# A change to a kernel

A Trainium2 kernel in Tile for eight cores. Each change is traced through the code before it is run; then its result is given, and at the end why.

## The inputs

From the reference program:

~~~python
kernel_name = 'mk_seq_postln_d1_jaxref_r4_ce4fcf'
_drawn_inputs = setup_float32
def setup_float32(seed: int=0):
    np.random.seed(seed)
    _w = jnp.asarray
    def _L0_attn_setup():
        import jax, jax.numpy as jnp
        import numpy as np
        B, N, D = (2, 512, 256)
        H, FD, HD = (16, 16, 64)
        ENC = 128
        EPS = 1e-12
        RD = 4.0
        RRD = 2.0
        R2 = float(np.sqrt(2.0))
        def taylor_exp(x):
            x2 = (x[..., :, None] * x[..., None, :]).reshape(*x.shape[:-1], FD * FD) / R2
            return jnp.concatenate([jnp.ones_like(x[..., :1]), x / RRD, x2 / RD], axis=-1)
        key = jax.random.key(0)
        ks = jax.random.split(key, 7)
        s = 1.0 / np.sqrt(D)
        x = jax.random.normal(ks[0], (B, N, D), dtype=jnp.float32)
        Wq = jax.random.normal(ks[1], (H * FD, D), dtype=jnp.float32) * s
        Wk = jax.random.normal(ks[2], (H * FD, D), dtype=jnp.float32) * s
        Wv = jax.random.normal(ks[3], (H * HD, D), dtype=jnp.float32) * s
        Wk_enc = jax.random.normal(ks[4], (H * FD, D), dtype=jnp.float32) * s
        Wv_enc = jax.random.normal(ks[5], (H * HD, D), dtype=jnp.float32) * s
        Wout = jax.random.normal(ks[6], (D, H * HD), dtype=jnp.float32) * s
        return {'x': x, 'Wq': Wq, 'Wk': Wk, 'Wv': Wv, 'Wk_enc': Wk_enc, 'Wv_enc': Wv_enc, 'Wout': Wout}
    _L0_attn_in = _L0_attn_setup()
    def _L0_ffn_setup():
        import jax, jax.numpy as jnp
        import numpy as np
        E, H, I = (8, 256, 1024)
        B, S = (4, 512)
        key = jax.random.key(0)
        k0, k1, k2, k3 = jax.random.split(key, 4)
        s = 0.02
        return {'hidden_states': jax.random.normal(k0, (B, S, H), dtype=jnp.float32), 'w1': jax.random.normal(k1, (E, H, I), dtype=jnp.float32) * s, 'b1': jnp.zeros((E, I), dtype=jnp.float32), 'w2': jax.random.normal(k2, (E, I, H), dtype=jnp.float32) * s, 'b2': jnp.zeros((E, H), dtype=jnp.float32), 'wr': jax.random.normal(k3, (H, E), dtype=jnp.float32) * s, 'br': jnp.zeros((E,), dtype=jnp.float32)}
    _L0_ffn_in = _L0_ffn_setup()
    _d = {'L0_attn_x': _L0_attn_in['x'], 'L0_attn_Wq': _L0_attn_in['Wq'], 'L0_attn_Wk': _L0_attn_in['Wk'], 'L0_attn_Wv': _L0_attn_in['Wv'], 'L0_attn_Wk_enc': _L0_attn_in['Wk_enc'], 'L0_attn_Wv_enc': _L0_attn_in['Wv_enc'], 'L0_attn_Wout': _L0_attn_in['Wout'], 'L0_ffn_w1': _L0_ffn_in['w1'], 'L0_ffn_b1': _L0_ffn_in['b1'], 'L0_ffn_w2': _L0_ffn_in['w2'], 'L0_ffn_b2': _L0_ffn_in['b2'], 'L0_ffn_wr': _L0_ffn_in['wr'], 'L0_ffn_br': _L0_ffn_in['br']}
    _x0 = _d['L0_attn_x']
    _d['L0_attn_x'] = jax.random.normal(jax.random.fold_in(jax.random.key(0), 1), (8, 512, 256), dtype=_x0.dtype)
    del _x0
    return _d
def setup_float32(seed=0):
    import zlib
    import numpy as np
    out = dict(_drawn_inputs(seed))
    spreads = {'L0_ffn_b1': (0.0, 0.409), 'L0_ffn_b2': (0.0, 0.1), 'L0_ffn_br': (0.0, 0.1)}
    factors = {}
    for name, (base, spread) in spreads.items():
        noise = np.random.default_rng([zlib.crc32(name.encode()), seed]).standard_normal(out[name].shape)
        drawn = base * np.exp(spread * noise) if base else spread * noise
        out[name] = jnp.asarray(drawn.astype(out[name].dtype))
    for name, factor in factors.items():
        out[name] = (out[name] * factor).astype(out[name].dtype)
    return out
def setup_inputs():
    return {k: jnp.asarray(v).astype(jnp.bfloat16) for k, v in setup_float32(0).items()}
~~~

## The kernel

This version passes the check below.

~~~python
from collections import deque
import concourse.bass as bass
from concourse import mybir
from concourse.masks import make_identity
from concourse.replica_groups import PhysicalAddress, get_dma_mask_from_physical, logical_to_physical_core_id
DT = mybir.dt
AF = mybir.ActivationFunctionType
ALU = mybir.AluOpType
BF = DT.bfloat16
F32 = DT.float32
AX = mybir.AxisListType
P = 128
NT = 4
D = 256
H = 16
HD = 64
E = 8
I = 1024
def input_shard_spec():
    return {"L0_attn_x": (("core_a", "core_b", "hbm"), None, None)}
def kernel(tc, ins, outs):
    nc = tc.nc
    out = outs[0]
    from contextlib import ExitStack
    with ExitStack() as st:
        cp = st.enter_context(tc.tile_pool(name="const", bufs=1))
        wk = st.enter_context(tc.tile_pool(name="work", bufs=2))
        body(tc, nc, ins, out, cp, wk)
def body(tc, nc, ins, out, cp, wk):
    ET = mybir.EngineType
    pid = nc.sync.partition_id()
    with tc.manual_schedule(engines={ET.PE}):
        with tc.tile_pool(name="psum", bufs=1, space=bass.MemoryType.PSUM) as ps:
            ctx = attention(tc, nc, ins, cp, wk, ps)
    with tc.manual_schedule(engines={ET.PE, ET.DVE, ET.Activation, ET.Pool}):
        with tc.tile_pool(name="psum2", bufs=1, space=bass.MemoryType.PSUM) as ps:
            with tc.collective(replica_groups=[list(range(8))], shared_outs=[ctx["every"][:]], sems=NT) as cc:
                mine = ffn(tc, nc, cc, cp, wk, ps, **ctx)
    write(tc, nc, pid, out, mine, ctx["every"])
def attention(tc, nc, ins, cp, wk, ps):
    V, S, G, T = nc.vector, nc.scalar, nc.gpsimd, nc.tensor
    x_d = ins["L0_attn_x"]
    g = lambda n: ins["L0_" + n][:]
    def ct(shape, dt, name):
        return cp.tile(shape, dt, name=name)
    uid = [0]
    def psS(dt=F32, shape=None):
        uid[0] += 1
        return ps.tile(shape or [P, 1024], dt, name=f"S{uid[0]}", tag="S", bufs=2)
    def psY(dt=F32, shape=None):
        uid[0] += 1
        return ps.tile(shape or [P, 512], dt, name=f"Y{uid[0]}", tag="Y", bufs=3)
    def psM(dt=F32, shape=None):
        uid[0] += 1
        return ps.tile(shape or [P, 512], dt, name=f"M{uid[0]}", tag="M", bufs=1)
    warm = ct([P, 512], BF, "warm")
    wsc = ct([P, 8], F32, "wsc")
    def keep_warm(n, w=512):
        p_ = psY()
        for _ in range(n):
            T.matmul(p_[:, 0:w], lhsT=warm[:, 0:P], rhs=warm[:, 0:w], start=True, stop=True, skip_group_check=True)
    V.memset(warm[:], 0.0)
    hm4 = ct([P, 4], F32, "hm4")
    hm = ct([P, 8], F32, "hm")
    V.memset(hm[:], 1.0)
    G.affine_select(hm[:], hm[:], pattern=[[-16, 8]], compare_op=ALU.is_ge, fill=0.0, base=0, channel_multiplier=1)
    G.affine_select(hm[:], hm[:], pattern=[[16, 8]], compare_op=ALU.is_ge, fill=0.0, base=15, channel_multiplier=-1)
    V.tensor_tensor(hm4[:], hm[:, 0:4], hm[:, 4:8], ALU.add)
    ident = ct([P, P], BF, "ident")
    make_identity(nc, ident[:])
    ones = ct([P, 512], BF, "ones")
    V.memset(ones[:], 1.0)
    tris = ct([P, P], BF, "tris")
    G.affine_select(tris[:], ones[:, 0:P], pattern=[[1, P]], compare_op=ALU.is_ge, fill=0.0, base=-1, channel_multiplier=-1)
    mhalf = ct([P, 1], F32, "mhalf")
    V.memset(mhalf[:], -0.5)
    iota_h = ct([P, 512], DT.float16, "iota_h")
    G.iota(iota_h[:], pattern=[[1, 512]], base=1, channel_multiplier=0, allow_small_or_imprecise_dtypes=True)
    iota8 = ct([P, E], DT.uint32, "iota8")
    S.activation(wsc[:], warm[:, 0:8], AF.Gelu)
    xT = ct([P, 2, 512], BF, "xT")
    wqT = ct([P, 2, D], BF, "wqT")
    wkT = ct([P, 2, D], BF, "wkT")
    wkeT = ct([P, 2, D], BF, "wkeT")
    wvT = ct([P, 2, 1024], BF, "wvT")
    wveT = ct([P, 2, 1024], BF, "wveT")
    WO = ct([P, 8, 272], BF, "WO")
    for d_, s_ in ((xT, x_d[0]), (wqT, g("attn_Wq")), (wkT, g("attn_Wk")), (wkeT, g("attn_Wk_enc")),
                   (wveT, g("attn_Wv_enc")), (wvT, g("attn_Wv")), (WO[:, :, 0:256], g("attn_Wout"))):
        nc.sync.dma_start_transpose(out=d_[:, :, :], in_=s_)
    wr = ct([P, 2, E], BF, "wr")
    nc.sync.dma_start(out=wr[:], in_=g("ffn_wr").rearrange("(t p) e -> p t e", p=P))
    br_p = ct([P, E], BF, "br_p")
    G.memset(br_p[:], 0.0)
    nc.sync.dma_start(out=br_p[0:1, :], in_=g("ffn_br").rearrange("(o e) -> o e", o=1))
    b1 = ct([P, I], BF, "b1")
    G.memset(b1[:], 0.0)
    b2 = ct([E, D], BF, "b2")
    nc.sync.dma_start(out=b1[0:E, :], in_=g("ffn_b1"))
    nc.sync.dma_start(out=b2[:], in_=g("ffn_b2"))
    wo = ct([P, 2, 1024], BF, "wo")
    nc.sync.dma_start(out=wo[:], in_=g("attn_Wout").rearrange("(t p) d -> p t d", p=P))
    w1 = [ct([P, 2, I], BF, f"w1_{e}") for e in range(E)]
    w2 = [ct([P, 8, D], BF, f"w2_{e}") for e in range(E)]
    for e in range(E):
        nc.sync.dma_start(out=w1[e][:], in_=g("ffn_w1")[e].rearrange("(k p) i -> p k i", p=P))
        nc.sync.dma_start(out=w2[e][:], in_=g("ffn_w2")[e].rearrange("(k p) d -> p k d", p=P))
    keep_warm(7)
    qf = ct([P, 2, 512], BF, "qf")
    kT = ct([P, 2, 512], BF, "kT")
    keT = ct([P, 2, P], BF, "keT")
    qm = [wk.tile([P, 4, 512], BF, name=f"qm{t}", tag="qm") for t in range(2)]
    def proj_qk(w_, t, n_):
        p_ = psY()
        for dk in range(2):
            T.matmul(p_[:, 0:n_], lhsT=w_[:, dk, t * P:(t + 1) * P], rhs=xT[:, dk, 0:n_], start=dk == 0, stop=dk == 1)
        return p_[:, 0:n_]
    def mask_q(t):
        for h in range(4):
            V.tensor_scalar(qm[t][:, h, :], qf[:, t, :], hm4[:, h:h + 1], None, ALU.mult)
    qp = [proj_qk(wqT, t, 512) for t in range(2)]
    V.tensor_copy(qf[:, 0, :], qp[0])
    S.copy(qf[:, 1, :], qp[1])
    mask_q(0)
    for t in range(2):
        S.copy(kT[:, t, :], proj_qk(wkT, t, 512))
    for t in range(2):
        S.copy(keT[:, t, :], proj_qk(wkeT, t, P))
    V.tensor_scalar(iota8[:], iota_h[:, 0:E], -1.0, None, ALU.add)
    vt = [ct([P, H, 65], BF, f"v{m}") for m in range(5)]
    for m in range(5):
        G.memset(vt[m][:, :, 64:65], 1.0)
    def v_half(m, hf):
        def f():
            p_ = psY()
            w_, tt = (wveT, 0) if m == 0 else (wvT, m - 1)
            for dk in range(2):
                T.matmul(p_[:], lhsT=xT[:, dk, tt * P:(tt + 1) * P], rhs=w_[:, dk, hf * 512:(hf + 1) * 512],
                         start=dk == 0, stop=dk == 1)
            (V.tensor_copy if hf else S.copy)(vt[m][:, 8 * hf:8 * hf + 8, 0:64], p_[:].rearrange("p (h e) -> p h e", e=64))
        return f
    every = ct([P, 8, NT, D], BF, "every")
    G.memset(every[:], 0.0)
    IW = ct([P, 2, 264], BF, "IW")
    lc = ct([P, 2, E], F32, "lc")
    G.memset(IW[:], 0.0)
    for dk in range(2):
        G.tensor_copy(IW[:, dk, dk * P:(dk + 1) * P], ident[:])
        G.tensor_copy(IW[:, dk, 256:264], wr[:, dk, :])
    b2T = ct([P, 2, E], F32, "b2T")
    b1T = ct([P, 8, E], F32, "b1T")
    def prep():
        p_ = psM()
        for k in range(8):
            for dk in range(2):
                T.matmul(p_[:, k * E:(k + 1) * E], lhsT=wo[:, dk, k * P:(k + 1) * P], rhs=wr[:, dk, :], start=dk == 0, stop=dk == 1)
        for dk in range(2):
            T.matmul(p_[:, 64:72], lhsT=ones[:, 0:P], rhs=wr[:, dk, :], start=dk == 0, stop=dk == 1)
        T.matmul(p_[:, 72:80], lhsT=ones[:, 0:P], rhs=br_p[:], start=True, stop=True)
        for m in range(8):
            T.matmul(p_[:, 128 + m * E:128 + (m + 1) * E], lhsT=b1[:, m * P:(m + 1) * P], rhs=ident[:, 0:E], start=True, stop=True)
        for m in range(2):
            T.matmul(p_[:, 192 + m * E:192 + (m + 1) * E], lhsT=b2[:, m * P:(m + 1) * P], rhs=ident[0:E, 0:E], start=True, stop=True)
        V.tensor_copy(WO[:, :, 256:264], p_[:, 0:64].rearrange("p (k e) -> p k e", e=E))
        V.tensor_copy(lc[:], p_[:, 64:80].rearrange("p (k e) -> p k e", e=E))
        V.tensor_copy(b1T[:], p_[:, 128:192].rearrange("p (k e) -> p k e", e=E))
        V.tensor_copy(b2T[:], p_[:, 192:208].rearrange("p (k e) -> p k e", e=E))
    yn = [wk.tile([P, 1024], BF, name=f"yn{j}", tag="yn", bufs=2) for j in range(NT)]
    yes = [ct([P, 2, 512], BF, f"ye{i_}") for i_ in range(2)]
    for y_ in yes:
        G.memset(y_[:], 0.0)
    x1b = ct([P, NT, D], BF, "x1b")
    oh = ct([P, NT, 2, E], BF, "oh")
    gate = ct([P, NT], F32, "gate")
    dl = ct([P, NT], F32, "dl")
    ORDER = (1, 2, 3, 0)
    fill = deque()
    Atiles, R, N = {}, {}, {}
    NA = 14
    def do_fill(budget):
        while fill and budget > 0:
            c_, f_ = fill.popleft()
            if f_ is not None:
                f_()
            budget -= c_
    def score_unit(j, t, m):
        s_ = psS()
        k_ = keT[:, t, :] if m == 0 else kT[:, t, (m - 1) * P:m * P]
        for q_ in range(2):
            rows = slice(64 * q_, 64 * q_ + 64)
            T.matmul(s_[:, q_ * 512:(q_ + 1) * 512], lhsT=k_[rows], rhs=qm[t][rows, :, j * P:(j + 1) * P],
                     start=True, stop=True)
        uid[0] += 1
        a_ = wk.tile([P, 8, P], BF, name=f"A{uid[0]}", tag="A", bufs=NA)
        S.activation(a_[:], s_[:].rearrange("p (h n) -> p h n", n=P), AF.Square, bias=1.0, scale=0.25)
        V.tensor_scalar(a_[:], a_[:], 1.0, None, ALU.add)
        if m == j + 1:
            G.affine_select(a_[:], a_[:], pattern=[[0, 8], [1, P]], compare_op=ALU.is_ge, fill=0.0, base=0, channel_multiplier=-1)
        Atiles[(j, t, m)] = a_
    def av_group(j, t, half):
        y_ = psY()
        yv = y_[:, 0:260].rearrange("p (h e) -> p h e", e=65)
        h0 = t * 8 + half * 4
        def head(i_):
            def f():
                for m in range(j + 2):
                    T.matmul(yv[:, i_, :], lhsT=Atiles[(j, t, m)][:, half * 4 + i_, :], rhs=vt[m][:, h0 + i_, :],
                             start=m == 0, stop=m == j + 1, skip_group_check=True)
            return f
        items = [(33 * (j + 2), head(i_)) for i_ in range(4)]
        def norm():
            z_ = wk.tile([P, 4], F32, name=f"z{j}_{t}_{half}", tag="z", bufs=4)
            V.tensor_scalar(z_[:], yv[:, :, 64], 2e-12, None, ALU.add)
            V.reciprocal(z_[:], z_[:])
            V.tensor_tensor(yn[j][:, h0 * 64:(h0 + 4) * 64].rearrange("p (h e) -> p h e", e=64), yv[:, :, 0:64],
                            z_[:].unsqueeze(2).broadcast_to([P, 4, 64]), ALU.mult)
        return items + [(0, norm)]
    def post(j):
        yT = wk.tile([P, 8, P], BF, name=f"yT{j}", tag="yT", bufs=2)
        st_ = wk.tile([P, 6], F32, name=f"st{j}", tag="st", bufs=2)
        mv = wk.tile([P, 2], F32, name=f"mv{j}", tag="mv", bufs=2)
        rs = wk.tile([P, 1], F32, name=f"rs{j}", tag="rs", bufs=2)
        nm = wk.tile([P, 1], F32, name=f"nm{j}", tag="nm", bufs=2)
        lg = wk.tile([P, E], F32, name=f"lg{j}", tag="lg", bufs=2)
        l2 = wk.tile([P, E], F32, name=f"l2{j}", tag="l2", bufs=2)
        mx = wk.tile([P, 8], F32, name=f"mx{j}", tag="mx", bufs=2)
        mi = wk.tile([P, 8], DT.uint32, name=f"mi{j}", tag="mi", bufs=2)
        c = {}
        def tr(t):
            def f():
                t_ = psY(BF, [P, 1024]) if j not in ORDER[-2:] else psS(BF, [P, 2048])
                for k in range(4):
                    T.transpose(t_[:, k * P:(k + 1) * P], yn[j][:, (4 * t + k) * P:(4 * t + k + 1) * P], ident[:])
                (S.copy if j in ORDER[-2:] else V.tensor_copy)(yT[:, 4 * t:4 * t + 4, :], t_[:, 0:512].rearrange("p (a b) -> p a b", b=P))
            return f
        def proj(t):
            def f():
                if t == 0:
                    c["r"] = psM() if j != ORDER[-1] else psY()
                r_ = c["r"]
                if t == 0:
                    for dk in range(2):
                        T.matmul(r_[:, 0:264], lhsT=xT[:, dk, j * P:(j + 1) * P], rhs=IW[:, dk, :], start=dk == 0, stop=False)
                for k in range(4 * t, 4 * t + 4):
                    T.matmul(r_[:, 0:264], lhsT=yT[:, k, :], rhs=WO[:, k, 0:264], start=False, stop=k == 7)
            return f
        def stats():
            r_ = c["r"]
            V.bn_stats(st_[:], r_[:, 0:256])
            V.bn_aggr(mv[:], st_[:])
            V.tensor_scalar(rs[:], mv[:, 1:2], 1e-5, None, ALU.add)
            G.tensor_tensor(rs[:], rs[:], mhalf[:], ALU.pow)
            V.tensor_scalar(l2[:], lc[:, 0, :], mv[:, 0:1], None, ALU.mult)
            V.tensor_tensor(lg[:], r_[:, 256:264], l2[:], ALU.subtract)
        def route():
            r_ = c["r"]
            V.scalar_tensor_tensor(lg[:], lg[:], rs[:, 0:1], lc[:, 1, :], ALU.mult, ALU.add)
            V.scalar_tensor_tensor(nm[:], mv[:, 0:1], -1.0, rs[:], ALU.mult, ALU.mult)
            V.max(mx[:], lg[:])
            V.max_index(mi[:], mx[:], lg[:])
            V.tensor_tensor(oh[:, j, 0, :], iota8[:], mi[:, 0:1].broadcast_to([P, E]), ALU.is_equal)
            V.tensor_tensor(oh[:, j, 1, :], iota8[:], mi[:, 0:1].broadcast_to([P, E]), ALU.is_gt)
            V.tensor_tensor(dl[:, j:j + 1], mx[:, 0:1], mx[:, 1:2], ALU.subtract)
            S.activation(x1b[:, j, :], r_[:, 0:256], AF.Identity, scale=rs[:, 0:1], bias=nm[:, 0:1])
        return [(264, tr(0)), (264, tr(1))], [(810, proj(0)), (540, proj(1))], [(0, stats), (0, route)]
    for m, hf in ((0, 0), (1, 0), (2, 0), (0, 1), (1, 1), (2, 1)):
        fill.append((530, v_half(m, hf)))
    n_unit = 0
    ready, done, later = [], [], deque()
    for j in ORDER:
        for t in range(2):
            for m in [j + 1, *range(1, j + 1), 0]:
                score_unit(j, t, m)
                if n_unit == 0:
                    mask_q(1)
                n_unit += 1
                if n_unit > 3:
                    do_fill(800)
                for group in ready:
                    fill.extend(group)
                    if later:
                        fill.extend(later.popleft())
                if ready:
                    later.extend(done)
                    done = []
                ready = []
            ready = [av_group(j, t, half) for half in range(2)]
            if (j, t) == (ORDER[0], 0):
                fill.append((950, prep))
            if j == ORDER[0]:
                for hf in range(2):
                    fill.append((530, v_half(3 + t, hf)))
        if j == ORDER[-2]:
            last2 = post(j)
        elif j != ORDER[-1]:
            done = post(j)
    for stage in later:
        fill.extend(stage)
    do_fill(1e9)
    with tc.manual_schedule(engines={mybir.EngineType.DVE, mybir.EngineType.Activation}):
        val, cnf, meta = tail(tc, nc, ct, psY, ready, last2, post(ORDER[-1]), keep_warm, ORDER, oh, ones, warm, tris)
    return dict(yes=yes, x1b=x1b, oh=oh, gate=gate, dl=dl, val=val, cnf=cnf, meta=meta, iota_h=iota_h,
                ident=ident, ones=ones, warm=warm, w1=w1, w2=w2, b1=b1, b1T=b1T, b2T=b2T, mhalf=mhalf, every=every, NA=NA)
def tail(tc, nc, ct, psY, ready, post3, post0, keep_warm, ORDER, oh, ones, warm, tris):
    V, T = nc.vector, nc.tensor
    tr3, proj3, (stats3, route3) = post3
    tr0, proj0, (stats0, route0) = post0
    run = lambda *fs: [f() for _, f in fs]
    run(*tr3)
    for group in ready:
        run(*group)
    run(*proj3, tr0[0], tr0[1], proj0[0], proj0[1], stats3, route3, stats0, route0)
    keep_warm(8)
    rk = psY()
    cn = psY()
    T.matmul(rk[:, 0:32], lhsT=ones[:, 0:P], rhs=warm[:, 0:32], start=True, stop=False, skip_group_check=True)
    for jj in range(NT):
        j = ORDER[jj]
        for k in range(jj + 1, NT):
            T.matmul(rk[:, ORDER[k] * E:(ORDER[k] + 1) * E], lhsT=ones[:, 0:P], rhs=oh[:, j, 0, :], start=False,
                     stop=False, skip_group_check=True)
        T.matmul(cn[:, 0:16], lhsT=ones[:, 0:P], rhs=oh[:, j, :, :], start=jj == 0, stop=jj == NT - 1)
        T.matmul(rk[:, j * E:(j + 1) * E], lhsT=tris[:], rhs=oh[:, j, 0, :], start=False, stop=jj == NT - 1,
                 skip_group_check=True)
    meta = ct([1, 16], DT.int32, "meta")
    cnf = ct([P, 8], F32, "cnf")
    val = ct([P, NT, E], F32, "val")
    V.tensor_scalar(meta[:, 0:8], cn[0:1, 0:8], 1.0, None, ALU.max)
    V.tensor_copy(meta[:, 8:16], cn[0:1, 8:16])
    V.scalar_tensor_tensor(val[:], rk[:, 0:32].rearrange("p (j e) -> p j e", e=E), 1.0, oh[:, :, 0, :], ALU.add, ALU.mult)
    V.tensor_copy(cnf[:], cn[:, 8:16])
    keep_warm(4)
    return val, cnf, meta
def ffn(tc, nc, cc, cp, wk, ps, yes, x1b, oh, gate, dl, val, cnf, meta, iota_h, ident, ones, warm, w1, w2, b1, b1T,
        b2T, mhalf, every, NA):
    V, S, G, T = nc.vector, nc.scalar, nc.gpsimd, nc.tensor
    uid = [0]
    def ct(shape, dt, name):
        return cp.tile(shape, dt, name=name)
    def psU(dt=F32, shape=None):
        uid[0] += 1
        return ps.tile(shape or [P, 2, 512], dt, name=f"U{uid[0]}", tag="U", bufs=2)
    def psX(dt=F32, shape=None):
        uid[0] += 1
        return ps.tile(shape or [P, 2, 512], dt, name=f"X{uid[0]}", tag="X", bufs=1)
    def psD(dt=F32, shape=None):
        uid[0] += 1
        return ps.tile(shape or [P, 512], dt, name=f"D{uid[0]}", tag="D", bufs=2)
    def counts(eng):
        key = str(eng.engine)[-4:].replace(".", "_")
        cs = [eng.alloc_register(f"cs{i_}_{key}") for i_ in range(3)]
        for r_, v_ in zip(cs, (1, 512, 2)):
            eng.reg_mov(r_, v_)
        r = [eng.alloc_register(f"cnt{i_}_{key}") for i_ in range(E)]
        eng.load(r, meta[0:1, 0:E])
        return cs, r
    def shapes(eng, cs, r, base, pair, step=None):
        one, w_, two = cs
        step = step or one
        d2 = (w_, two) if pair else (one, one)
        sh = [eng.shape_register(base + e) for e in range(E)]
        for h_ in range(2):
            eng.move_shape(sh[4 * h_:4 * h_ + 4], [[(step, r[4 * h_ + e]), d2, (one, one), (one, one)] for e in range(4)])
        return sh
    def offsets(eng):
        ro = [eng.alloc_register(f"off{i_}_{eng.engine.name}") for i_ in range(E)]
        eng.load(ro, meta[0:1, E:2 * E])
        return [eng.snap(x_, min_val=0, max_val=512) for x_ in ro]
    cs_v, r_v = counts(V)
    sh_v1 = shapes(V, cs_v, r_v, 0, False)
    cs_p, r_p = counts(T)
    sh_pe = shapes(T, cs_p, r_p, 0, False)
    zero_p = T.alloc_register("zero_p")
    T.reg_mov(zero_p, 0)
    sh_pe0 = shapes(T, cs_p, r_p, E, False, zero_p)
    cs_a, r_a = counts(S)
    sh_a = shapes(S, cs_a, r_a, 0, True)
    sh_a1 = shapes(S, cs_a, r_a, E, False)
    def at(shape, name):
        return wk.tile(shape, BF, name=name, tag="A", bufs=NA)
    xes, hts, pes = {}, {}, {}
    pt2 = [at([P, 2, 512], f"PT{s}") for s in range(2)]
    PT = [pt2[s // 2][:, s % 2] for s in range(NT)]
    ysT = ct([P, 2, 1024], BF, "ysT")
    pm2 = [at([P, 2, 512], f"Pm{j}") for j in range(2)]
    Pm = [pm2[j // 2][:, j % 2] for j in range(NT)]
    sl8 = ct([P, NT, E], F32, "sl8")
    slot = ct([P, NT], F32, "slot")
    gt = ct([P, NT], F32, "gt")
    def pbuild(e):
        pe_ = wk.tile([P, NT, 512], BF, name=f"pe{e}", tag="pe", bufs=2)
        for j in range(NT):
            V.tensor_scalar(pe_[:, j, :].shape_from_register(sh_v1[e]), iota_h[:].shape_from_register(sh_v1[e]),
                            val[:, j, e:e + 1], None, ALU.is_equal)
        pes[e] = pe_
    def disp(e):
        s_ = psX()
        xes[e] = xe = wk.tile([P, 2, 512], BF, name=f"xe{e}", tag="xe", bufs=2)
        def mm(k, j):
            return lambda: T.matmul(s_[:, k, :].shape_from_register(sh_pe[e]), lhsT=x1b[:, j, k * P:(k + 1) * P],
                                    rhs=pes[e][:, j, :].shape_from_register(sh_pe[e]), start=j == 0, stop=j == NT - 1)
        def evac():
            V.tensor_copy(xe[:].shape_from_register(sh_v2[e]), s_[:].shape_from_register(sh_v2[e]))
        return [mm(k, j) for k in range(2) for j in range(NT)], evac
    def up(e, mp):
        if mp == 0:
            hts[e] = wk.tile([P, 8, 512], BF, name=f"ht{e}", tag="big", bufs=2)
        paired = mp % 2 == (e == E - 1)
        u_ = psU()
        mms = []
        for i_ in range(2):
            m = 2 * mp + i_
            o_ = u_[:, i_, :].shape_from_register(sh_pe[e])
            if paired:
                mms.append(lambda o_=o_, m=m: T.matmul(
                    o_, lhsT=b1[:, m * P:(m + 1) * P], rhs=ident[:, e:e + 1].broadcast_to([P, 512]).shape_from_register(sh_pe0[e]),
                    start=True, stop=False))
            for k in range(2):
                mms.append(lambda o_=o_, m=m, k=k: T.matmul(
                    o_, lhsT=w1[e][:, k, m * P:(m + 1) * P], rhs=xes[e][:, k, :].shape_from_register(sh_pe[e]),
                    start=not paired and k == 0, stop=k == 1))
        def gelu():
            if not paired:
                for i_ in range(2):
                    m = 2 * mp + i_
                    S.activation(hts[e][:, m, :].shape_from_register(sh_a1[e]), u_[:, i_, :].shape_from_register(sh_a1[e]), AF.Gelu,
                                 bias=b1T[:, m, e:e + 1])
                return
            S.activation(hts[e][:, 2 * mp:2 * mp + 2, :].shape_from_register(sh_a[e]), u_[:].shape_from_register(sh_a[e]), AF.Gelu)
        return mms, gelu
    def down(e):
        ye = yes[e % 2]
        halves = []
        for m2 in range(2):
            def half(m2=m2):
                p_ = psD()
                o_ = p_[:].shape_from_register(sh_pe[e])
                mms = [lambda k=k: T.matmul(o_, lhsT=w2[e][:, k, m2 * P:(m2 + 1) * P],
                                            rhs=hts[e][:, k, :].shape_from_register(sh_pe[e]), start=k == 0, stop=k == 7)
                       for k in range(8)]
                def evac():
                    V.tensor_scalar(ye[:, m2, :].shape_from_register(sh_v1[e]), p_[:].shape_from_register(sh_v1[e]),
                                    b2T[:, m2, e:e + 1], None, ALU.add)
                    if e >= E - 3:
                        V.tensor_copy(ysT[:, m2, bass.ds(o_dve[e], 512)], ye[:, m2, :])
                    elif m2:
                        G.tensor_copy(ysT[:, :, bass.ds(o_pool[e], 512)], ye[:])
                return mms, evac
            halves.append(half)
        return halves
    def slots():
        V.tensor_tensor(sl8[:], oh[:, :, 0, :], cnf[:].unsqueeze(1).broadcast_to([P, NT, E]), ALU.mult)
        V.tensor_tensor(sl8[:], sl8[:], val[:], ALU.add)
        V.tensor_reduce(slot[:], sl8[:], AX.X, ALU.add)
        V.tensor_scalar(gate[:], gt[:], 0.5, 0.5, ALU.mult, ALU.add)
    def pm_build(j):
        (G if j < 2 else V).tensor_scalar(Pm[j], iota_h[:], slot[:, j:j + 1], gate[:, j:j + 1], ALU.is_equal, ALU.mult)
    def pt_build(s):
        t_ = psX(BF, [P, 2048])
        for j in range(NT):
            T.transpose(t_[:, j * P:(j + 1) * P], Pm[j][:, s * P:(s + 1) * P], ident[:])
        V.tensor_copy(PT[s], t_[:, 0:512])
    S.activation(gt[:], dl[:], AF.Tanh, scale=0.5)
    pbuild(0)
    sh_v2 = shapes(V, cs_v, r_v, E, True)
    mms, evac = disp(0)
    for f in mms:
        f()
    pbuild(1)
    evac()
    o_pool = offsets(G)
    o_dve = offsets(V)
    for e in range(E):
        dn = down(e - 1) if e else []
        dmm, devac = disp(e + 1) if e + 1 < E else ([], None)
        for mp in range(4):
            umm, gelu = up(e, mp)
            for f in umm:
                f()
            gelu()
            if mp < 2:
                for f in dmm[4 * mp:4 * mp + 4]:
                    f()
            if dn:
                if mp % 2 == 0:
                    dq, yevac = dn[mp // 2]()
                for f in dq[4 * (mp % 2):4 * (mp % 2) + 4]:
                    f()
            if mp == 0 and e + 2 < E:
                pbuild(e + 2)
            if mp == 1:
                if devac:
                    devac()
                if e == 0:
                    slots()
                if dn:
                    yevac()
            if mp == 2 and 3 <= e <= 6:
                pt_build(e - 3)
            if mp == 3 and dn:
                yevac()
        if e in (0, 1):
            pm_build(e)
        if e in (1, 2):
            pm_build(e + 1)
    S.activation(gt[:, 0:1], gt[:, 0:1], AF.Sqrt)
    pst = [psU()[:, 0, 0:256], psU()[:, 0, 0:256], psX()[:, 0, 0:256]]
    for half in down(E - 1):
        mms, evac = half()
        for f in mms:
            f()
        evac()
    for j in range(NT - 1):
        T.matmul(pst[j], lhsT=ident[:], rhs=x1b[:, j, :], start=True, stop=False)
    ys = at([P, NT, D], "ys")
    ts_ = [psD(BF, [P, 1024]) for _ in range(2)]
    for dk in range(2):
        for s in range(NT):
            T.transpose(ts_[s // 2][:, (s % 2) * 256 + dk * P:(s % 2) * 256 + (dk + 1) * P], ysT[:, dk, s * P:(s + 1) * P], ident[:])
    for h_ in range(2):
        (V.tensor_copy if h_ == 0 else S.copy)(ys[:, 2 * h_:2 * h_ + 2, :], ts_[h_][:, 0:512].rearrange("p (s d) -> p s d", d=D))
    mine = [at([P, D], f"mine{j}") for j in range(NT)]
    pst.append(psD()[:, 0:256])
    for j in range(NT):
        for s in range(NT):
            T.matmul(pst[j], lhsT=PT[s][:, j * P:(j + 1) * P], rhs=ys[:, s, :], start=j == NT - 1 and s == 0, stop=s == NT - 1 and j < NT - 1)
    T.matmul(pst[NT - 1], lhsT=ident[:], rhs=x1b[:, NT - 1, :], start=False, stop=True)
    st_ = ct([P, NT, 6], F32, "st2")
    mv = ct([P, NT, 2], F32, "mv2")
    rs = ct([P, NT], F32, "rs2")
    nm = ct([P, NT], F32, "nm2")
    eps = ct([P, 1], F32, "eps")
    V.memset(eps[:], 1e-5)
    def stats(j):
        V.bn_stats(st_[:, j, :], pst[j])
        V.bn_aggr(mv[:, j, :], st_[:, j, :])
        S.activation(rs[:, j:j + 1], mv[:, j, 1:2], AF.Sqrt, bias=eps[:])
    def norm(j):
        V.reciprocal(rs[:, j:j + 1], rs[:, j:j + 1])
        if j == 0:
            V.tensor_scalar(mine[j][:], pst[j], mv[:, j, 0:1], rs[:, j:j + 1], ALU.subtract, ALU.mult)
        else:
            V.scalar_tensor_tensor(nm[:, j:j + 1], mv[:, j, 0:1], -1.0, rs[:, j:j + 1], ALU.mult, ALU.mult)
    def norm_act(j):
        S.activation(mine[j][:], pst[j], AF.Identity, scale=rs[:, j:j + 1], bias=nm[:, j:j + 1])
    stats(0)
    stats(1)
    norm(0)
    stats(2)
    norm(1)
    norm_act(1)
    stats(3)
    norm(2)
    norm_act(2)
    norm(3)
    norm_act(3)
    send(tc, cc, mine, every)
    return mine
def send(tc, cc, mine, every):
    def engines(src, dst):
        mask = get_dma_mask_from_physical(src, dst)
        return mask, bin(mask).count("1")
    for arm in tc.SwitchCoreId([mybir.EngineType.Pool]):
        rank = arm.logical % 8
        base = arm.logical - rank
        phys = [logical_to_physical_core_id(base + r, arm.node_id_4) for r in range(8)]
        root = PhysicalAddress.from_phys(phys[0], node_id=arm.node_id_4)
        if not rank:
            cc.wait_entry_barrier(synchronizes=[])
        for j in range(NT):
            if rank:
                cc.remote_dma(every[:, rank, j, :], mine[j][:], remote_sem=cc.sems[j], pid=root.pnc,
                              routing_id=root.rid, dma_engine_mask=engines(phys[rank], phys[0])[0])
            else:
                cc.wait_inc(cc.sems[j], sum(engines(phys[r], phys[0])[1] for r in range(1, 8)),
                            acquire=[every[:, 1:8, j, :]])
def write(tc, nc, pid, out, mine, every):
    with tc.If(pid == 0):
        for j in range(NT):
            nc.sync.dma_start(out=out[0, j * P:(j + 1) * P, :], in_=mine[j][:])
        for j in range(NT):
            nc.sync.dma_start(out=out[1:8, j * P:(j + 1) * P, :].rearrange("r p d -> p r d"), in_=every[:, 1:8, j, :])
~~~

## The check

Each version is built for the chip and then run in the instruction-level simulator with its race detector on. The run must end, and the outputs must be finite and agree with the reference within bounds. A version can fail by a data race, a semaphore race, a deadlock, NaN or inf, wrong values, a read of memory that it has not written, or a refusal by the build. The simulator fills memory that was never written with NaN and refuses most reads of bytes that still belong to an earlier tile. Tile gives a tile its slot at its first write; tiles of one tag take their slots in the order in which the code first writes them, while other ready work may be reordered; a deadlock over slots is found when the kernel is built.

## Change 1, to the kernel above

~~~diff
--- before.py
+++ after.py
@@ -77,7 +77,9 @@
     iota_h = ct([P, 512], DT.float16, "iota_h")
     G.iota(iota_h[:], pattern=[[1, 512]], base=1, channel_multiplier=0, allow_small_or_imprecise_dtypes=True)
     iota8 = ct([P, E], DT.uint32, "iota8")
-    S.activation(wsc[:], warm[:, 0:8], AF.Gelu)
+    eps = ct([P, 1], F32, "eps1")
+    V.memset(eps[:], 1e-5)
+    S.activation(wsc[:], warm[:, 0:8], AF.Sqrt)
     xT = ct([P, 2, 512], BF, "xT")
     wqT = ct([P, 2, D], BF, "wqT")
     wkT = ct([P, 2, D], BF, "wkT")
@@ -137,7 +139,7 @@
             for dk in range(2):
                 T.matmul(p_[:], lhsT=xT[:, dk, tt * P:(tt + 1) * P], rhs=w_[:, dk, hf * 512:(hf + 1) * 512],
                          start=dk == 0, stop=dk == 1)
-            (V.tensor_copy if hf else S.copy)(vt[m][:, 8 * hf:8 * hf + 8, 0:64], p_[:].rearrange("p (h e) -> p h e", e=64))
+            V.tensor_copy(vt[m][:, 8 * hf:8 * hf + 8, 0:64], p_[:].rearrange("p (h e) -> p h e", e=64))
         return f
     every = ct([P, 8, NT, D], BF, "every")
     G.memset(every[:], 0.0)
@@ -173,7 +175,7 @@
     oh = ct([P, NT, 2, E], BF, "oh")
     gate = ct([P, NT], F32, "gate")
     dl = ct([P, NT], F32, "dl")
-    ORDER = (1, 2, 3, 0)
+    ORDER = (0, 1, 2, 3)
     fill = deque()
     Atiles, R, N = {}, {}, {}
     NA = 14
@@ -193,28 +195,41 @@
         uid[0] += 1
         a_ = wk.tile([P, 8, P], BF, name=f"A{uid[0]}", tag="A", bufs=NA)
         S.activation(a_[:], s_[:].rearrange("p (h n) -> p h n", n=P), AF.Square, bias=1.0, scale=0.25)
-        V.tensor_scalar(a_[:], a_[:], 1.0, None, ALU.add)
+        if m:
+            V.tensor_scalar(a_[:], a_[:], 1.0, None, ALU.add)
         if m == j + 1:
             G.affine_select(a_[:], a_[:], pattern=[[0, 8], [1, P]], compare_op=ALU.is_ge, fill=0.0, base=0, channel_multiplier=-1)
         Atiles[(j, t, m)] = a_
-    def av_group(j, t, half):
+    def av_start(j, t, half):
         y_ = psY()
+        h0 = t * 8 + half * 4
+        T.matmul(y_[:, 0:260], lhsT=ones[:, 0:P], rhs=vt[0][:, h0:h0 + 4, :], start=True, stop=False, skip_group_check=True)
+        return y_
+    def av_block(y_, j, t, half, m, last):
+        for i_ in range(4):
+            T.matmul(y_[:, i_ * 65:(i_ + 1) * 65], lhsT=Atiles[(j, t, m)][:, half * 4 + i_, :],
+                     rhs=vt[m][:, t * 8 + half * 4 + i_, :], start=False, stop=last, skip_group_check=True)
+    def norm(y_, j, t, half):
         yv = y_[:, 0:260].rearrange("p (h e) -> p h e", e=65)
         h0 = t * 8 + half * 4
-        def head(i_):
-            def f():
-                for m in range(j + 2):
-                    T.matmul(yv[:, i_, :], lhsT=Atiles[(j, t, m)][:, half * 4 + i_, :], rhs=vt[m][:, h0 + i_, :],
-                             start=m == 0, stop=m == j + 1, skip_group_check=True)
-            return f
-        items = [(33 * (j + 2), head(i_)) for i_ in range(4)]
-        def norm():
-            z_ = wk.tile([P, 4], F32, name=f"z{j}_{t}_{half}", tag="z", bufs=4)
-            V.tensor_scalar(z_[:], yv[:, :, 64], 2e-12, None, ALU.add)
-            V.reciprocal(z_[:], z_[:])
-            V.tensor_tensor(yn[j][:, h0 * 64:(h0 + 4) * 64].rearrange("p (h e) -> p h e", e=64), yv[:, :, 0:64],
-                            z_[:].unsqueeze(2).broadcast_to([P, 4, 64]), ALU.mult)
-        return items + [(0, norm)]
+        z_ = wk.tile([P, 4], F32, name=f"z{j}_{t}_{half}", tag="z", bufs=4)
+        return [lambda: V.tensor_scalar(z_[:], yv[:, :, 64], 2e-12, None, ALU.add),
+                lambda: V.reciprocal(z_[:], z_[:]),
+                lambda: V.tensor_tensor(yn[j][:, h0 * 64:(h0 + 4) * 64].rearrange("p (h e) -> p h e", e=64), yv[:, :, 0:64],
+                                        z_[:].unsqueeze(2).broadcast_to([P, 4, 64]), ALU.mult)]
+    def av_group(j, t, half):
+        c = {}
+        def start():
+            c["y"] = av_start(j, t, half)
+        def block(m, last):
+            return lambda: av_block(c["y"], j, t, half, m, last)
+        def norms():
+            for f in norm(c["y"], j, t, half):
+                f()
+        ms = unit_order(j)
+        return [(133, start)] + [(132, block(m, m == ms[-1])) for m in ms] + [(0, norms)]
+    def unit_order(j):
+        return [j + 1, *range(1, j + 1), 0]
     def post(j):
         yT = wk.tile([P, 8, P], BF, name=f"yT{j}", tag="yT", bufs=2)
         st_ = wk.tile([P, 6], F32, name=f"st{j}", tag="st", bufs=2)
@@ -226,32 +241,32 @@
         mx = wk.tile([P, 8], F32, name=f"mx{j}", tag="mx", bufs=2)
         mi = wk.tile([P, 8], DT.uint32, name=f"mi{j}", tag="mi", bufs=2)
         c = {}
-        def tr(t):
+        def tr(k0, n, eng):
             def f():
-                t_ = psY(BF, [P, 1024]) if j not in ORDER[-2:] else psS(BF, [P, 2048])
-                for k in range(4):
-                    T.transpose(t_[:, k * P:(k + 1) * P], yn[j][:, (4 * t + k) * P:(4 * t + k + 1) * P], ident[:])
-                (S.copy if j in ORDER[-2:] else V.tensor_copy)(yT[:, 4 * t:4 * t + 4, :], t_[:, 0:512].rearrange("p (a b) -> p a b", b=P))
+                t_ = psY(BF, [P, 1024])
+                for k in range(n):
+                    T.transpose(t_[:, k * P:(k + 1) * P], yn[j][:, (k0 + k) * P:(k0 + k + 1) * P], ident[:])
+                eng(yT[:, k0:k0 + n, :], t_[:, 0:n * P].rearrange("p (a b) -> p a b", b=P))
             return f
-        def proj(t):
+        def proj(k0, n):
             def f():
-                if t == 0:
-                    c["r"] = psM() if j != ORDER[-1] else psY()
+                if k0 == 0:
+                    c["r"] = psM()
                 r_ = c["r"]
-                if t == 0:
+                if k0 == 0:
                     for dk in range(2):
                         T.matmul(r_[:, 0:264], lhsT=xT[:, dk, j * P:(j + 1) * P], rhs=IW[:, dk, :], start=dk == 0, stop=False)
-                for k in range(4 * t, 4 * t + 4):
+                for k in range(k0, k0 + n):
                     T.matmul(r_[:, 0:264], lhsT=yT[:, k, :], rhs=WO[:, k, 0:264], start=False, stop=k == 7)
             return f
         def stats():
             r_ = c["r"]
             V.bn_stats(st_[:], r_[:, 0:256])
             V.bn_aggr(mv[:], st_[:])
-            V.tensor_scalar(rs[:], mv[:, 1:2], 1e-5, None, ALU.add)
-            G.tensor_tensor(rs[:], rs[:], mhalf[:], ALU.pow)
+            S.activation(rs[:], mv[:, 1:2], AF.Sqrt, bias=eps[:])
             V.tensor_scalar(l2[:], lc[:, 0, :], mv[:, 0:1], None, ALU.mult)
             V.tensor_tensor(lg[:], r_[:, 256:264], l2[:], ALU.subtract)
+            V.reciprocal(rs[:], rs[:])
         def route():
             r_ = c["r"]
             V.scalar_tensor_tensor(lg[:], lg[:], rs[:, 0:1], lc[:, 1, :], ALU.mult, ALU.add)
@@ -262,54 +277,70 @@
             V.tensor_tensor(oh[:, j, 1, :], iota8[:], mi[:, 0:1].broadcast_to([P, E]), ALU.is_gt)
             V.tensor_tensor(dl[:, j:j + 1], mx[:, 0:1], mx[:, 1:2], ALU.subtract)
             S.activation(x1b[:, j, :], r_[:, 0:256], AF.Identity, scale=rs[:, 0:1], bias=nm[:, 0:1])
-        return [(264, tr(0)), (264, tr(1))], [(810, proj(0)), (540, proj(1))], [(0, stats), (0, route)]
-    for m, hf in ((0, 0), (1, 0), (2, 0), (0, 1), (1, 1), (2, 1)):
-        fill.append((530, v_half(m, hf)))
+        return tr, proj, stats, route
+    def v_fill(m):
+        return [[(530, v_half(m, hf))] for hf in range(2)]
+    LAST = ORDER[-1]
+    posts = {j: post(j) for j in ORDER}
     n_unit = 0
-    ready, done, later = [], [], deque()
+    fill.extend([(530, v_half(0, 0)), (530, v_half(1, 0)), (530, v_half(0, 1)), (530, v_half(1, 1))])
+    ready, later = [], deque()
     for j in ORDER:
+        tr, proj, stats, route = posts[j]
         for t in range(2):
-            for m in [j + 1, *range(1, j + 1), 0]:
+            ms = unit_order(j)
+            for i_, m in enumerate(ms):
                 score_unit(j, t, m)
                 if n_unit == 0:
                     mask_q(1)
                 n_unit += 1
                 if n_unit > 3:
-                    do_fill(800)
+                    do_fill(750)
+                if (j, t) == (LAST, 1):
+                    if i_ == 1:
+                        do_fill(1e9)
+                        ys_ = [av_start(j, t, half) for half in range(2)]
+                    if i_ >= 1:
+                        for half in range(2):
+                            av_block(ys_[half], j, t, half, ms[i_ - 1], False)
                 for group in ready:
                     fill.extend(group)
                     if later:
                         fill.extend(later.popleft())
                 if ready:
-                    later.extend(done)
-                    done = []
+                    while later:
+                        fill.extend(later.popleft())
                 ready = []
-            ready = [av_group(j, t, half) for half in range(2)]
+            if (j, t) != (LAST, 1):
+                ready = [av_group(j, t, half) for half in range(2)]
+                ready.append([(264, tr(4 * t, 4, V.tensor_copy))])
+                if t == 0 or j != LAST:
+                    ready.append([(810 if t == 0 else 540, proj(4 * t, 4))])
+                if t == 1:
+                    ready.append([(0, stats), (0, route)])
             if (j, t) == (ORDER[0], 0):
-                fill.append((950, prep))
-            if j == ORDER[0]:
-                for hf in range(2):
-                    fill.append((530, v_half(3 + t, hf)))
-        if j == ORDER[-2]:
-            last2 = post(j)
-        elif j != ORDER[-1]:
-            done = post(j)
-    for stage in later:
-        fill.extend(stage)
-    do_fill(1e9)
+                ready.append([(950, prep)])
+            if j < NT - 1:
+                later.append([(530, v_half(j + 2, t))])
     with tc.manual_schedule(engines={mybir.EngineType.DVE, mybir.EngineType.Activation}):
-        val, cnf, meta = tail(tc, nc, ct, psY, ready, last2, post(ORDER[-1]), keep_warm, ORDER, oh, ones, warm, tris)
+        for half in range(2):
+            av_block(ys_[half], LAST, 1, half, ms[-1], True)
+        for f in zip(*(norm(ys_[half], LAST, 1, half) for half in range(2))):
+            for g_ in f:
+                g_()
+        tr, proj, stats, route = posts[LAST]
+        tr(4, 2, S.copy)()
+        tr(6, 2, V.tensor_copy)()
+        proj(4, 2)()
+        proj(6, 2)()
+        stats()
+        route()
+        S.activation(wsc[:], warm[:, 0:8], AF.Gelu)
+        val, cnf, meta = counting(tc, nc, ct, psY, keep_warm, ORDER, oh, ones, warm, tris)
     return dict(yes=yes, x1b=x1b, oh=oh, gate=gate, dl=dl, val=val, cnf=cnf, meta=meta, iota_h=iota_h,
                 ident=ident, ones=ones, warm=warm, w1=w1, w2=w2, b1=b1, b1T=b1T, b2T=b2T, mhalf=mhalf, every=every, NA=NA)
-def tail(tc, nc, ct, psY, ready, post3, post0, keep_warm, ORDER, oh, ones, warm, tris):
+def counting(tc, nc, ct, psY, keep_warm, ORDER, oh, ones, warm, tris):
     V, T = nc.vector, nc.tensor
-    tr3, proj3, (stats3, route3) = post3
-    tr0, proj0, (stats0, route0) = post0
-    run = lambda *fs: [f() for _, f in fs]
-    run(*tr3)
-    for group in ready:
-        run(*group)
-    run(*proj3, tr0[0], tr0[1], proj0[0], proj0[1], stats3, route3, stats0, route0)
     keep_warm(8)
     rk = psY()
     cn = psY()
~~~

### Trace

1. Hunks in order.
   - Warm-up: new tile `eps1` [128,1] F32, `V.memset`, and the first activation on `wsc` becomes Sqrt.
   - `v_half`: both halves evacuated by Vector.
   - `ORDER` becomes (0, 1, 2, 3).
   - `score_unit`: the `+1` is skipped for m == 0.
   - `av_start`/`av_block`/`norm`/`av_group`: PSUM tag Y, one wide matmul over columns 0:260, then four narrow ones per m.
   - `post`: `tr(k0, n, eng)` on tag Y, `proj(k0, n)` always on tag M, and `stats` with Sqrt on Scalar and a Vector reciprocal.
   - Scheduling loop: budget 750, new contents of `ready` and `later`, and `prep` moved from `fill` into `ready`.
   - Tail: the last half of j = 3 is inlined, and `counting` replaces `tail`.

2. `eps1`. `V.memset(eps[:], 1e-5)` stands before every use. It is fp32 [P,1] in SBUF, passed as a per-partition bias, which Scalar accepts. Name `eps1` differs from the later `eps` in `ffn`. This closes on that memset.

3. `v_half` on Vector: a PSUM fp32 source into bf16 SBUF, with one PSUM input. The `vt[m]` columns 0:64 are written by it and column 64 by `G.memset(vt[m][:, :, 64:65], 1.0)`, so all 65 are covered.

4. Is the algebra of m = 0 still right? Before, a_ = Square + 1 and the sum was a_ᵀ·v. Now a_ = Square, and `av_start` adds `ones[:, 0:P]`ᵀ·`vt[0][:, h0:h0 + 4, :]`, the missing 1·v over 128 keys, for 4×65 = 260 columns. Block 0 is never causal-masked, because the mask is applied only at m == j + 1 ≥ 1. The totals agree, including the denominator column 64.

5. Accumulation flags. `av_start` uses `start=True` on 260 fp32 columns (1040 bytes, one bank), which clears the bank's bits and sets those 260 columns. Each `av_block` matmul uses `start=False` on columns inside 0:260, so it adds. In the old form each head's `start=m == 0` cleared the bank after earlier heads were finished. The new form interleaves heads with only one clear, which matches the Trainium skill's PSUM page: one `first_mm` first, the rest without. No fault.

6. Run the loop by hand. Initially `fill` = v(0,0), v(1,0), v(0,1), v(1,1), each 530.
   - (j=0, t=0): `unit_order(0)` = [1, 0]. Units 1 and 2 do no fill. After the loop `ready` = [av(0,0,0), av(0,0,1)], then `[(264, tr(0, 4))]`, then `[(810 ..., proj(0, 4))]`. t is 0, so no stats. Then `if (j, t) == (ORDER[0], 0): ready.append([(950, prep)])` appends `prep` last. `later` = [v(2,0)].
   - (0,1), unit 3: n_unit = 3, no fill. The groups are extended: av(0,0,0), v(2,0), av(0,0,1), tr(0), proj(0,4), prep.
   - Unit 4: 750 pops v(0,0) and v(1,0). After (0,1): `ready` = av(0,1,0), av(0,1,1), tr(4), proj(4,4), stats+route.
   - Unit 5 (1,0): pops v(0,1) and v(1,1), then those five groups join the back of the queue, with v(2,1) among them.
   - Units 6 to 8: av(0,0,0) 397 and v(2,0) 530; then av(0,0,1) 397, tr 264, proj(0,4) 810; then prep 950.

7. Question: does `proj(0, 4)` of j = 0 need anything from `prep`? It reads `rhs=WO[:, k, 0:264]`. The transposing DMA writes only `WO[:, :, 0:256]`. Columns 256:264 are written solely by `V.tensor_copy(WO[:, :, 256:264], ...)` in `prep`. `fill` is a FIFO (`popleft`), so the four matmuls k = 0..3 are traced before that write. That is a read of eight columns never written, on every schedule.

8. Question: who holds tag M at that point? `psM` has `bufs=1`. `proj(0, 4)` does `c["r"] = psM()` and first-writes it with the IW matmuls, so r of j = 0 owns the only slot. Its remaining accessors are `proj(4, 4)`, whose matmuls write `r_[:, 0:264]` with `stop=k == 7`, then `stats` and `route`. All of these sit behind av(0,1,*) and so behind `prep` in the queue.

9. `prep` then does `p_ = psM()`, and its first write is a `T.matmul` on `p_[:, k * E:(k + 1) * E]`. This needs the slot of r, which frees only after `route` of j = 0. `route` reads r after `proj(4, 4)`. TensorE is inside `tc.manual_schedule(engines={ET.PE})`, so its instructions keep program order: the `prep` matmuls precede the matmuls of `proj(4, 4)`. The `prep` matmul waits for the release of r, and the release waits for TensorE instructions behind it. That is a closed cycle.

10. Could anything break the cycle? A second slot would, but the tag has one. Reordering of ready work would not: TensorE order is fixed, and `proj(4, 4)` reads the `WO` columns that `prep` writes. An earlier `prep` would, but the earlier version's `fill.append((950, prep))` has been removed and replaced by the `ready` entry after `proj`. Earlier, the j = first `proj` came through `done`/`later`, well after `prep`; that separation is gone. The cycle stands.

11. A slots (NA = 14). Units 1 and 2 are freed by about unit 7, and j = 0's second pair a few units later. For j = 3 each t supplies 5·750 = 3750 of budget, against two av groups of 793 plus 264 and 810, that is 2660. The lag stays near one group, so fewer than 14 tiles are live. This tag adds no second cycle.

12. Y slots (bufs = 3) at the tail. `do_fill(1e9)` at i_ == 1 empties the queue before both `av_start` calls take two slots. No other Y tile is opened until `tr(4, 2)`, which takes the third; `tr(6, 2)` waits for a norm that precedes it in the code. This is sound.

13. The later M sequence: r of j = 1 opens only after `route` of j = 0 in the FIFO, and likewise for the others. r of j = 3 has `proj(0,4)` drained before the tail's `proj(4, 2)` and `proj(6, 2)`, where k = 7 carries the stop. Only `prep` cuts into an open r.

14. Stats: Scalar Sqrt with bias eps, then a Vector reciprocal, gives the same 1/sqrt(var + 1e-5) as the power of -0.5. The `lg` and `nm` reads follow the reciprocal. No concern.

15. Weighing. Two faults share one cause, `prep` queued behind the first `proj`: the unwritten `WO` columns, seen only when the simulator executes the matmul, and the slot cycle on tag M. The cycle is certain in the fixed TensorE order and is found while the kernel is built, before any simulated read. The forecast is a deadlock, with the unwritten read as the alternative if the build got through.

Verdict before the run: it deadlocks (chance of passing: 2 in 100).

### Result

The version deadlocked.

~~~text
concourse.bass_interp.DeadlockException: Deadlock detected!
Tile M33_416 (needed by I-417, InstMatmult from kernel.py::158) is waiting for a slot of tag 'M' of pool 'psum' (bufs=1); all of that tag's slots are held by M30_402.
If the tiles on a line above must be live at the same time, raise bufs= for their tag or give some of them another tag.
Core 0, ins I-418, InstMatmult from kernel.py::158 deadlocked waiting for instruction I-417, InstMatmult from kernel.py::158 to start in instruction I-418
Core 0, ins I-419, InstMatmult from kernel.py::158 deadlocked waiting for instruction I-418, InstMatmult from kernel.py::158 to start in instruction I-419
Core 0, ins I-423, InstMatmult from kernel.py::158 deadlocked waiting for instruction I-418, InstMatmult from kernels/tile_own_3
~~~

## Trying a fix

Steps 7 to 10 found this: recounting names, M30_402 is r from `proj(0, 4)` at j = 0, and M33_416, needed by I-417, is the tile of `prep`. Appending `prep` directly to `fill` puts it before both `proj` groups, which also writes WO columns 256:264 first.

~~~diff
--- before.py
+++ after.py
@@ -320,5 +320,5 @@
                     ready.append([(0, stats), (0, route)])
             if (j, t) == (ORDER[0], 0):
-                ready.append([(950, prep)])
+                fill.append((950, prep))
             if j < NT - 1:
                 later.append([(530, v_half(j + 2, t))])
~~~

After (0,0) `fill` holds four `v_half` entries, then `prep`; `proj` joins at unit 3. Thus `prep` releases M through Vector copies before r opens. Recounted, `prep` runs at unit 6, A units 1 and 2 finish at unit 8, 3 and 4 at 10, 5 to 7 at 12, 8 to 10 at 15, all inside 14 slots. Y, yn and the later M tiles close in order. The remaining risk is a fault never simulated before. Chance of passing: 89 in 100.

The patched version passed the check.

The run confirms that the patched version builds and passes; it was not run on a chip. The patch cures the fault for the check, by placing `prep` before the opening of r. It gives up only the change's later place for `prep`, behind the first attention groups. By the same queue order, putting `prep` in `ready` ahead of the `proj` entry should also serve; that was not run. The run does not test the `WO` read by itself.

## Why change 1 failed

The rule comes from the check and the code: a tile takes its slot at its first write and holds it until its last accessor, and `manual_schedule` keeps TensorE in program order. So on a tag with `bufs=1` the first TensorE write of another tile must not stand ahead of TensorE work that the release of the open tile still needs. Before the change, `fill.append((950, prep))` ran ahead of every `proj`, the first of which reached the queue through `done` and `later`.

On a chip. The build stops while the instructions are being ordered, so no program exists and nothing reaches a chip.

The trace in hindsight. The forecast was right. Steps 6, 8 and 9 decided it: the order of the queue, the single M slot, then the fixed TensorE order.

Step 11 is false where it sets "for j = 3 each t supplies 5·750 = 3750 of budget" against "two av groups of 793". During (3, 0) the queue holds j = 2 groups of 661 each. The 793 groups arrive after the first unit of (3, 1), and `do_fill(1e9)` at the next unit empties them. Its "fewer than 14 tiles are live" was not counted; the pass shows no slot cycle on that tag in the patched version.

The second fault, in step 7, is the read of `WO` columns 256:264 before `prep` writes them. It was not reached in the run of change 1, since the build stopped first. The patched version lacks it: `prep` comes before every `proj`.

To carry over. When a change requeues pieces of work that share a PSUM tag with `bufs=1` on an engine held to program order, list first write and last accessor of each tile in queue order. Where another tile of the tag opens between them, check whether the remaining accessors of the first are on that engine or depend on its later work: if they are or do, the slot never frees. Accessors on other engines that need none of that later work can still free it. Check also that the producer of each operand is queued first.
